# A change to a kernel

A Trainium2 kernel in raw Bass. Each change is traced through the code before it is run; then its result is given, and at the end why.

## The inputs

From the reference program:

~~~python
kernel_name = 'mk_adaln_ffn_d1_seqx_r8_3a8685'
~~~

The reference program's inputs, by name, type and shape:

~~~text
x: float32 [32, 32, 512]
itok_B_0_23: int32 [32]
L0_cond_W: float32 [512, 512]
L0_cond_b: float32 [512]
L0_cond_lora_As: float32 [32, 512, 16]
L0_cond_lora_Bs: float32 [32, 16, 512]
L0_ffn_router_w: float32 [512, 16]
L0_ffn_router_b: float32 [16]
L0_ffn_router_bias: float32 [16]
L0_ffn_ew1: float32 [16, 512, 128]
L0_ffn_eb1: float32 [16, 128]
L0_ffn_ew2: float32 [16, 512, 128]
L0_ffn_eb2: float32 [16, 128]
L0_ffn_ew3: float32 [16, 128, 512]
L0_ffn_eb3: float32 [16, 512]
L0_ffn_sw1: float32 [512, 256]
L0_ffn_sb1: float32 [256]
L0_ffn_sw2: float32 [512, 256]
L0_ffn_sb2: float32 [256]
L0_ffn_sw3: float32 [256, 512]
L0_ffn_sb3: float32 [512]
~~~

## The kernel

This version passes the check below. Parts that the changes do not touch are left out, as marked.

~~~python
from contextlib import ExitStack
import concourse.bass as bass
from concourse import mybir
# ... lines 4 to 9 stand in the diff
P = 128
SEQS, SEQ_LEN, DIM = 32, 32, 512
T = SEQS * SEQ_LEN
TILES = T // P
KC = DIM // P
SLOTS, RANK = 32, 16
LORA_SCALE = 32 / RANK
SEQ_PER_GROUP = P // RANK
GROUPS_L = SEQS * RANK // P
# ... lines 19 to 24 stand in the diff
W12 = KC * 2 * INTER
IC = SHARED // P
HALF = T // 2
XCHUNKS = GROUPS_L + 1
WARM_UP = 16
SHARED_OUT = TILES - 1
BIG = 3.0e38
UNROLL = 4
XT_RING = 4
EXPERTS_PER_LOAD = 4
ARENA_KIB = 180
LOOP_END = BLOCKS - BLOCKS % UNROLL
# ... lines 37 to 42 stand in the diff
    xt_rows = nc.dram_tensor("xt_rows", (T, DIM), F32, kind="Internal").ap()
    y_rows = nc.dram_tensor("y_rows", (K * T + BLOCKS * P, DIM), F32, kind="Internal").ap()
    with ExitStack() as ctx:
        def sb(name, shape, dt=F32):
            return ctx.enter_context(nc.sbuf_tensor(name, shape, dt))
        def sem(name):
            return ctx.enter_context(nc.semaphore(name))
        bank = [ctx.enter_context(nc.psum_tensor(f"bank{i}", [P, 512], F32)) for i in range(8)]
# ... lines 51 to 54 left out
        rb_sb = sb("rb_sb", [P, E])
        rbias_sb = sb("rbias_sb", [P, E])
        sb12_sb = sb("sb12_sb", [P, 2, IC])
# ... lines 58 to 66 left out
        yg_sb = at(0, "yg_sb", [P, TILES, K, DIM])
# ... lines 68 to 75 left out
        x_sb = at(112, "x_sb", [P, TILES, DIM])
# ... lines 77 to 83 left out
        sw3_raw = at(144, "sw3_raw", [P, IC, DIM])
        sw3_split = at(148, "sw3_h", [P, IC, DIM], F32R), at(144, "sw3_l", [P, IC, DIM], F32R)
# ... lines 86 to 89 left out
        onehot_off = at(152, "onehot_off", [P, K * TILES, P], F32R)
        hsT_sb = at(160, "hsT_sb", [P, IC, T])
        hsT_split = at(152, "hsT_h", [P, IC, T], F32R), at(160, "hsT_l", [P, IC, T], F32R)
        blk_tok = at(168, "blk_tok", [P, K * TILES, BPAD], F32R)
        blk_hit = at(172, "blk_hit", [P, K * TILES, BPAD])
        selpos = at(170, "selpos", [P, K, TILES, E])
        xg_sb = at(168, "xg_sb", [P, 4, DIM])
# ... lines 97 to 115 stand in the diff
        lora_row = sb("lora_row", [P, GROUPS_L], I32)
        lg = sb("lg", [P, TILES, E])
        lgs = sb("lgs", [P, TILES, E])
# ... lines 119 to 139 stand in the diff
        eid_f = sb("eid_f", [1, BPAD])
        top_f = sb("top_f", [1, 1])
        nused = sb("nused", [1, 1], I32)
        ngroups = sb("ngroups", [1, 1], I32)
        nused_even = sb("nused_even", [1, 1], I32)
        even16 = sb("even16", [1, 1])
# ... lines 146 to 157 stand in the diff
        slot_no = sb("slot_no", [P, BPAD])
        seq_in, small_in, x_in, b12_in, sw3_in = (
            sem("seq_in"), sem("small_in"), sem("x_in"), sem("b12_in"), sem("sw3_in"))
        condW_in = [sem(f"condW_in{k}") for k in range(KC)]
        xT_in = [sem(f"xT_in{c}") for c in range(XCHUNKS)]
        sw12_in, experts_in = sem("sw12_in"), sem("experts_in")
        lora_in = [sem(f"lora_in{g}") for g in range(GROUPS_L)]
        condW_hi, condW_done, rw_hi, rw_done = sem("condW_hi"), sem("condW_done"), sem("rw_hi"), sem("rw_done")
        xT_hi, xT_done, sw12_hi, sw12_done = sem("xT_hi"), sem("xT_done"), sem("sw12_hi"), sem("sw12_done")
        loraA_hi, loraA_done, loraB_hi, loraB_done = (
            sem("loraA_hi"), sem("loraA_done"), sem("loraB_hi"), sem("loraB_done"))
        lhT_hi, lhT_done, xtT_hi, xtT_done = sem("lhT_hi"), sem("lhT_done"), sem("xtT_hi"), sem("xtT_done")
        pool_step, consts_ready, consts_f = sem("pool_step"), sem("consts_ready"), sem("consts_f")
        lora_row_ready = sem("lora_row_ready")
        loraA_turned, lh_done, lh_masked = sem("loraA_turned"), sem("lh_done"), sem("lh_masked")
# ... lines 173 to 180 stand in the diff
            sem("left_ready"), sem("blk_hit_ready"), sem("blk_tok_ready"), sem("slot_row_ready"))
        slot_tok_ready, eid_ready, gate_ready, gateT_done, gateT_copied = (
            sem("slot_tok_ready"), sem("eid_ready"), sem("gate_ready"), sem("gateT_done"), sem("gateT_copied"))
        sh_gate_done, sh_up_done, sh_silu, sh_hidden = (
            sem("sh_gate_done"), sem("sh_up_done"), sem("sh_silu"), sem("sh_hidden"))
        gathered = [sem(f"gathered{s}") for s in range(4)]
        xg_turned, xgT_copied, a_done, pre_ready, act_ready, h_ready = (
            sem("xg_turned"), sem("xgT_copied"), sem("a_done"), sem("pre_ready"), sem("act_ready"), sem("h_ready"))
        h_turned, hT_copied, y_done, y_copied = sem("h_turned"), sem("hT_copied"), sem("y_done"), sem("y_copied")
        y_scattered = [sem(f"y_scattered{s}") for s in range(2)]
        shared_done, acc_shared, y_in = sem("shared_done"), sem("acc_shared"), [sem(f"y_in{i}") for i in range(TILES)]
        acc_done, out_stored = sem("acc_done"), sem("out_stored")
        def xt_place(i):
            return xt_ring[i % XT_RING // 2][:, i % 2, :]
# ... lines 195 to 201 stand in the diff
            return eng.value_load(eid[0:1, LOOP_AT:LOOP_AT + 1], min_val=FULL - UNROLL, max_val=LOOP_END - UNROLL)
        def blocks_left(eng):
            return eng.value_load(eid[0:1, LEFT_AT:LEFT_AT + 1], min_val=0, max_val=DRAINED)
        def each_group(eng, first, top, group):
# ... lines 206 to 221 left out
        def xT_chunk(c):
            return (0, slice(c * P, (c + 1) * P)) if c < 2 else (c - 1, slice(0, GT))
# ... lines 224 to 226 left out
        def _(sp):
# ... lines 228 to 242 left out
            sp.dma_start(rb_sb[:], router_b.partition_broadcast(P)).then_inc(small_in, 16)
            sp.dma_start(rbias_sb[:], router_bias.partition_broadcast(P)).then_inc(small_in, 16)
# ... lines 245 to 260 left out
            sp.wait_ge(sh_up_done, IC)
            sp.dma_start(b12_sb[:], b12.partition_broadcast(P)).then_inc(b12_in, 16)
            sp.wait_ge(sh_up_done, 2 * IC)
            for i in range(TILES):
                sp.wait_ge(y_copied, UNROLL + i)
                sp.dma_start(x_sb[:, i, :], x[i * P:(i + 1) * P, :]).then_inc(x_in, 16)
            sp.wait_ge(slot_row_ready, 1)
            even = sp.value_load(eid[0:1, EVEN_AT:EVEN_AT + 1], min_val=16 * FULL // 2, max_val=16 * (BLOCKS + 1) // 2)
            odd = sp.value_load(eid[0:1, ODD_AT:ODD_AT + 1], min_val=16 * FULL // 2, max_val=16 * BLOCKS // 2)
# ... lines 270 to 274 left out
            for i in range(TILES):
                sp.dma_start(yg_sb[:, i], y_rows[0:K * T, :].rearrange("(k i p) d -> i p k d", k=K, p=P)[i]
                             ).then_inc(y_in[i], 16)
            for n in range(TILES):
                i = out_order[n]
                sp.wait_ge(acc_done, n + 1)
                sp.dma_start(out[i * P:(i + 1) * P, :], x_sb[:, i, :]).then_inc(out_stored, 16)
            sp.wait_ge(out_stored, 16 * TILES)
        @block.gpsimd
        def _(pool):
            pool.iota(part_i[:], pattern=[[0, 1]], base=0, channel_multiplier=1).then_inc(consts_ready, 1)
            pool.iota(cols_i[:], pattern=[[1, P]], base=0, channel_multiplier=0).then_inc(consts_ready, 1)
            pool.iota(slot_no_i[:], pattern=[[P, BPAD]], base=0, channel_multiplier=1).then_inc(consts_ready, 1)
            pool.memset(ident[:], 0.0).then_inc(pool_step, 1)
# ... lines 289 to 302 stand in the diff
            def gather_lora(g):
                if g >= 2:
                    pool.wait_ge(loraA_turned, g - 1)
                    pool.wait_ge(loraB_done, g - 1)
                pool.indirect_dma_start(lora_raw[:, g % 2, :], None, lora,
                                        bass.IndirectOffsetOnAxis(ap=lora_row[:, g:g + 1], axis=0)).then_inc(lora_in[g], 16)
# ... lines 309 to 326 stand in the diff
                pool.wait_ge(xt_stored[s], 16 * TILES // XT_RING)
            def gather(b):
                if b >= 4:
                    pool.wait_ge(xg_turned, b - 3)
# ... lines 331 to 358 left out
            for i in range(SHARED_OUT):
                pool.wait_ge(scaled, K * (i + 1))
                pool.tensor_tensor(yg_sb[:, i, 0, :], yg_sb[:, i, 0, :], yg_sb[:, i, 1, :], ALU.add).then_inc(pair_added, 1)
        @block.scalar
        def _(act):
# ... lines 364 to 370 left out
            def hi_lora(g):
# ... lines 372 to 374 left out
                act.copy(loraA_split[0][:, g % 2], bank[5][:].rearrange("p (k r) -> p k r", k=KC)).then_inc(loraA_hi, 1)
# ... lines 376 to 381 left out
                    act.wait_ge(cond_done, 2 * g)
                act.copy(lhT_split[0][:], lhT_sb[:]).then_inc(lhT_hi, 1)
            def hi_xtT(i):
                act.wait_ge(xt_turned, i + 1)
# ... lines 386 to 391 stand in the diff
                hi_condW(k)
            hi_xT(1)
            hi_xT(2)
            hi_lora(0)
            hi_lhT(0)
            for i in range(TILES):
# ... lines 398 to 403 stand in the diff
                if i % 2 == 0 and g + 2 < XCHUNKS:
                    hi_xT(g + 2)
                if i == 1:
                    load_experts(act, 0, E // 2, w12_sb, w12)
                if i in (3, 4):
# ... lines 409 to 419 stand in the diff
                act.activation(sg_sb[:, u % 2, :], hidden_bank(u, 0)[:], ACT.Silu,
                               bias=sb12_sb[:, 0, u % IC:u % IC + 1]).then_inc(sh_silu, 1)
            def hi_hs(u):
# ... lines 423 to 428 stand in the diff
            for s in range(2):
# ... lines 430 to 437 stand in the diff
            def copy_xgT(b, s):
                act.wait_ge(xg_turned, b + 1)
                act.copy(xgT_sb[:, s % 2], bank[s % 2][:].rearrange("p (k t) -> p k t", k=KC)).then_inc(xgT_copied, 1)
# ... lines 441 to 443 left out
            def copy_hT(b, s):
                act.wait_ge(h_turned, b + 1)
                act.copy(hT_sb[:, s % 2, :], bank[4][:, 0:P]).then_inc(hT_copied, 1)
            def steps(b, s):
                copy_hT(b, s)
# ... lines 449 to 455 stand in the diff
            def group(b):
                for s in range(UNROLL):
                    steps(b + s, s)
# ... lines 459 to 464 left out
                        silu(top + (UNROLL + s + 1), s + 1)
            each_group(act, 0, top, group)
            drained(act, drain)
# ... lines 468 to 474 stand in the diff
            made = [0]
            def then(ins):
# ... lines 477 to 486 stand in the diff
            dve.wait_ge(seq_in, 16)
            then(dve.tensor_copy(slot_f[:], slot_i[:]))
            then(dve.tensor_scalar(slot_f2[:], slot_f[:], float(RANK), None, ALU.mult))
# ... lines 490 to 497 stand in the diff
            def lo_condW(k):
                dve.wait_ge(condW_hi, k + 1)
                rest(condW_split[1][:, k, :], condW_raw[:, k, :], condW_split[0][:, k, :], condW_done)
# ... lines 501 to 505 left out
            def lo_lora(g):
                dve.wait_ge(loraA_hi, g + 1)
                rest(loraA_split[1][:, g % 2], bank[5][:].rearrange("p (k r) -> p k r", k=KC),
# ... lines 509 to 511 left out
            def mask_lh(g):
                dve.wait_ge(lh_done, g + 1)
                dve.tensor_tensor(lhT_sb[:], bank[4][:, 0:GT], lmask[:].rearrange("p q r -> p (q r)"), ALU.mult
                                  ).then_inc(lh_masked, 1)
                dve.wait_ge(lhT_hi, g + 1)
                rest(lhT_split[1][:], lhT_sb[:], lhT_split[0][:], lhT_done)
            def lo_xtT(i):
                dve.wait_ge(xtT_hi, i + 1)
# ... lines 520 to 525 stand in the diff
                lo_condW(k)
            lo_xT(1)
            lo_xT(2)
            lo_lora(0)
            dve.wait_ge(consts_ready, 5)
# ... lines 531 to 534 left out
            rest(rw_split[:, :, 1, :], rw_raw[:], rw_split[:, :, 0, :], rw_done)
            for i in range(TILES):
                dve.wait_ge(cond_done, i + 1)
# ... lines 538 to 543 stand in the diff
                if i % 2 == 1 and g < GROUPS_L:
                    mask_lh(g)
                lo_xtT(i)
# ... lines 547 to 551 left out
            def hidden(u):
                dve.wait_ge(sh_up_done, u + 1)
                dve.wait_ge(sh_silu, u + 1)
                n, c = u // IC, u % IC
# ... lines 556 to 612 stand in the diff
            dve.tensor_tensor(blk_hit[:], blk_i[:].unsqueeze(2).to_broadcast([P, NJ, BPAD]),
                              cols_i[:, 0:BPAD].unsqueeze(1).to_broadcast([P, NJ, BPAD]), ALU.is_equal).then_inc(blk_hit_ready, 1)
            for j in range(0, NJ, NJ // 2):
# ... lines 616 to 634 stand in the diff
            then(dve.tensor_scalar(eid[0:1, LOOP_AT:LOOP_AT + 1], top_f[:], float(UNROLL), None, ALU.subtract))
            then(dve.tensor_scalar(eid[:, 0:BPAD], eid_f[:], float(E - 1), None, ALU.min))
            dve.wait_ge(left_ready, 1)
            dve.engine_nop().then_inc(eid_ready, 1)
            then(dve.tensor_scalar(slot_f32, slot_pair[:], float(K * T), None, ALU.add))
            then(dve.tensor_scalar(slot_empty, slot_pair[:], 0.0, None, ALU.is_equal))
            then(dve.tensor_tensor(slot_empty, slot_empty, slot_no[:], ALU.mult))
            then(dve.tensor_tensor(slot_row[:], slot_f32, slot_empty, ALU.add))
            then(dve.tensor_scalar(nused_even[:], nused[:], -2, None, ALU.bitwise_and))
# ... lines 644 to 651 stand in the diff
                dve.wait_ge(a_done, b + 1)
                dve.tensor_tensor(pre_sb[:, s % 2, :], bank[2 + s % 2][:, 0:2 * INTER],
                                  b12_sb[:, bass.ds(e * (2 * INTER), 2 * INTER)], ALU.add).then_inc(pre_ready, 1)
            def times_up(b, s):
                dve.wait_ge(act_ready, b + 1)
                dve.tensor_tensor(h_sb[:, s % 2, :], gl_sb[:, s % 2, :], pre_sb[:, s % 2, INTER:], ALU.mult).then_inc(h_ready, 1)
            def copy_y(b, s):
# ... lines 659 to 661 left out
                dve.tensor_copy(y_sb[:, s % 2, :], bank[5 + s % 2][:]).then_inc(y_copied, 1)
            add_bias(0, 0)
            times_up(0, 0)
            for b in range(UNROLL):
# ... lines 666 to 669 left out
                n, c = b // IC, b % IC
                unit = (slice(None), c, slice(n * HALF, (n + 1) * HALF))
                rest(hsT_split[1][unit], hsT_sb[unit], hsT_split[0][unit], hs_done)
                if b < IC:
# ... lines 674 to 690 left out
            def add_shared(i):
                dve.wait_ge(shared_done, i + 1)
                dve.tensor_tensor(x_sb[:, i, :], x_sb[:, i, :], shared_bank(i)[:], ALU.add).then_inc(acc_shared, 1)
            def add_experts(i):
                if i < SHARED_OUT:
                    dve.wait_ge(pair_added, i + 1)
                    dve.wait_ge(acc_shared, i + 1)
                    dve.tensor_tensor(x_sb[:, i, :], x_sb[:, i, :], yg_sb[:, i, 0, :], ALU.add).then_inc(acc_done, 1)
                    return
                dve.wait_ge(y_in[i], 16)
# ... lines 701 to 707 stand in the diff
                ins.then_inc(acc_done, 1)
            for i in range(TILES):
                add_shared(i)
# ... lines 711 to 722 left out
        def _(pe):
            def product(out, a, b, start, stop):
                for n, (p, q) in enumerate(((0, 0), (0, 1), (1, 0))):
                    mm = pe.matmul(out, a[p], b[q], start=(start and n == 0), stop=(stop and n == 2))
                return mm
# ... lines 728 to 739 left out
            def turn_lora(g):
                pe.wait_ge(lora_in[g], 16)
                for k in range(KC):
                    mm = pe.transpose(bank[5][:, k * P:(k + 1) * P], lora_raw[:, g % 2, k * P:(k + 1) * P], ident[:])
                mm.then_inc(loraA_turned, 1)
            def lora_h(g):
                pe.wait_ge(loraA_done, g + 1)
                pe.wait_ge(xT_done, g + 2)
                for k in range(KC):
                    mm = product(bank[4][:, 0:GT], [part[:, g % 2, k, :] for part in loraA_split],
                                 [part[:, k, :] for part in xT_split[g]],
                                 start=(k == 0), stop=(k == KC - 1))
                mm.then_inc(lh_done, 1)
# ... lines 753 to 759 left out
            def turn_xt(i):
                pe.wait_ge(xt_ready, i + 1)
                if i >= 2:
                    pe.wait_ge(xtT_done, i - 1)
                for k in range(KC):
                    mm = pe.transpose(bank[2 + i % 2][:, k * P:(k + 1) * P], xt_place(i)[:, k * P:(k + 1) * P], ident[:])
# ... lines 766 to 771 stand in the diff
                    pe.matmul(bank[6][:, 2 * i * E:2 * (i + 1) * E], hi[:, k, t:t + P],
# ... lines 773 to 785 stand in the diff
                    if last == KC:
                        mm.then_inc((sh_gate_done, sh_up_done)[m], 1)
            pe.wait_ge(consts_ready, 4)
            for _ in range(WARM_UP):
                pe.transpose(bank[7][:, 0:P], ident[:], ident[:])
# ... lines 791 to 795 left out
            for i in range(TILES):
# ... lines 797 to 804 left out
                if i >= TILES - 2:
                    shared_up(0, (0,), (i - TILES + 2) * KC // 2, (i - TILES + 3) * KC // 2)
# ... lines 807 to 814 left out
                    pe.wait_ge(rw_done, 1)
                if i >= 1:
                    logits(i - 1)
# ... lines 818 to 837 stand in the diff
                    pe.wait_ge(onehots_ready, j // TILES + 1)
# ... lines 839 to 848 stand in the diff
                    mm.then_inc(gateT_done, 1)
            def turn_xg(b, s):
                pe.wait_ge(gathered[s % 4], ((b - s % 4) + 4) * 4)
                for k in range(KC):
                    mm = pe.transpose(bank[s % 2][:, k * P:(k + 1) * P], xg_sb[:, s % 4, k * P:(k + 1) * P], ident[:])
                mm.then_inc(xg_turned, 1)
            def expert_of(b):
                return pe.value_load(eid[0:1, bass.ds(b, 1)], min_val=0, max_val=E - 1)
            def up(b, s, e, first, last):
                if first == 0:
                    pe.wait_ge(xgT_copied, b + 1)
                for k in range(first, last):
                    mm = pe.matmul(bank[2 + s % 2][:, 0:2 * INTER], xgT_sb[:, s % 2, k, :],
                                   w12_sb[:, bass.ds(e * W12 + k * 2 * INTER, 2 * INTER)],
                                   start=(k == 0), stop=(k == KC - 1))
                if last == KC:
                    mm.then_inc(a_done, 1)
            def turn_h(b, s):
                pe.wait_ge(h_ready, b + 1)
                pe.transpose(bank[4][:, 0:P], h_sb[:, s % 2, :], ident[:]).then_inc(h_turned, 1)
            def down(b, s):
                e = expert_of(b)
# ... lines 871 to 873 left out
                pe.matmul(bank[5 + s % 2][:], hT_sb[:, s % 2, :], w3_sb[:, bass.ds(e * DIM, DIM)],
                          start=True, stop=True).then_inc(y_done, 1)
            def steps(b, s):
                e = expert_of(b + 1)
                up(b + 1, s + 1, e, 0, KC // 2)
                turn_h(b, s)
# ... lines 880 to 893 stand in the diff
            def group(b):
                for s in range(UNROLL):
                    steps(b + s, s)
            def drain(n):
                for s in range(n):
                    b = top + (UNROLL + s)
                    if s + 1 < n:
                        e = expert_of(b + 1)
                        up(b + 1, s + 1, e, 0, KC // 2)
                    turn_h(b, s)
                    if s + 2 < n:
                        turn_xg(b + 2, s + 2)
                    if s + 1 < n:
                        up(b + 1, s + 1, e, KC // 2, KC)
# ... lines 908 to 915 left out
            pe.wait_ge(sw3_done, IC)
            pe.wait_ge(hs_done, 2 * IC)
            for i in range(TILES):
                if i >= 4:
                    pe.wait_ge(acc_shared, i - 3)
                for c in range(IC):
# ... lines 922 to 925 left out
def kernel(x, itok_B_0_23, L0_cond_W, L0_cond_b, L0_cond_lora_As, L0_cond_lora_Bs, L0_ffn_router_w,
# ... lines 927 to 934 left out
    xf = np.asarray(x).reshape(T, DIM)
    w12 = np.concatenate([np.asarray(L0_ffn_ew1), np.asarray(L0_ffn_ew2)], axis=-1)
    w12 = w12.reshape(E, KC, P, 2 * INTER).transpose(0, 2, 1, 3).reshape(E, P, W12)
    laid = {
        "x": xf,
        "xT": xf.T.reshape(KC, P, T),
        "seq_slot": np.repeat(np.asarray(itok_B_0_23), RANK).reshape(GROUPS_L, P).T,
        "condWT": np.asarray(L0_cond_W).T.reshape(KC, P, DIM),
# ... lines 943 to 953 left out
        "sb12": np.stack([np.asarray(L0_ffn_sb1).reshape(IC, P).T, np.asarray(L0_ffn_sb2).reshape(IC, P).T], axis=1),
# ... lines 955 to 962 left out
    args.append(nc.dram_tensor("out_0", (T, DIM), F32, kind="ExternalOutput").ap())
# ... lines 964 to 966 left out
~~~

## The check

Each version is built for the chip and then run in the instruction-level simulator with its race detector on. The run must end, and the outputs must be finite and agree with the reference within bounds. A version can fail by a data race, a semaphore race, a deadlock, NaN or inf, wrong values, a read of memory that it has not written, or a refusal by the build. The simulator fills memory that was never written with NaN and refuses most reads of bytes that still belong to an earlier tile.

## Change 1, to the kernel above

~~~diff
--- before.py
+++ after.py
@@ -4,6 +4,8 @@
 F32 = mybir.dt.float32
 F32R = mybir.dt.float32r
 I32 = mybir.dt.int32
+U32 = mybir.dt.uint32
+BF16 = mybir.dt.bfloat16
 ALU = mybir.AluOpType
 ACT = mybir.ActivationFunctionType
 AX = mybir.AxisListType
@@ -19,6 +21,8 @@
 GT = T // GROUPS_L
 E, INTER, SHARED = 16, 128, 256
 GROUPS, PER_GROUP, LIM, K = 4, 4, 2, 2
+PAIRS = 4
+TOP = 8
 BLOCKS = (K * T + E * (P - 1)) // P
 FULL = K * T // P
 BPAD = 32
@@ -37,6 +41,7 @@
 DRAINED = BLOCKS - LOOP_END
 LOOP_AT, LEFT_AT, EVEN_AT, ODD_AT = range(BPAD, BPAD + 4)
 assert E // 2 == TILES == 2 * GROUPS_L
+assert K <= LIM and 2 * PAIRS == TILES and P == 1 << 7
 assert LOOP_END == 28 and DRAINED == UNROLL - 1 == 3 and FULL % UNROLL == 0
 def program(nc, x, xT, seq_slot, condWT, cond_b, lora, router_w, router_b, router_bias,
             w12, b12, w3, b3s, sw12, sb12, sw3, out):
@@ -97,19 +102,16 @@
         sg_sb = at(176, "sg_sb", [P, 2, HALF])
         ident = sb("ident", [P, P])
         ones = sb("ones", [P, P])
-        upper_r = sb("upper_r", [P, P], F32R)
-        ones_r = sb("ones_r", [P, P], F32R)
+        upper_b = sb("upper_b", [P, P], BF16)
+        ones_b = sb("ones_b", [P, P], BF16)
         lmask = sb("lmask", [P, SEQ_PER_GROUP, SEQ_LEN])
         tri16 = sb("tri16", [P, E, E])
-        tri4 = sb("tri4", [P, GROUPS, GROUPS])
         cols_i = sb("cols_i", [P, P], I32)
         cols = sb("cols", [P, P])
         part_i = sb("part_i", [P, 1], I32)
         part16_i = sb("part16_i", [P, 1], I32)
         part16 = sb("part16", [P, 1])
         slot_no_i = sb("slot_no_i", [P, BPAD], I32)
-        thr = sb("thr", [P, TILES])
-        desc = sb("desc", [P, E])
         slot_i = sb("slot_i", [P, GROUPS_L], I32)
         slot_f = sb("slot_f", [P, GROUPS_L])
         slot_f2 = sb("slot_f2", [P, GROUPS_L])
@@ -119,21 +121,18 @@
         ex = sb("ex", [P, TILES, E])
         sc = sb("sc", [P, TILES, E])
         sc1 = sb("sc1", [P, TILES, E])
+        best = sb("best", [P, TILES, TOP])
+        best_at = sb("best_at", [P, TILES, TOP], U32)
         tmp = sb("tmp", [P, TILES, E])
         red = sb("red", [P, TILES])
         red2 = sb("red2", [P, TILES])
-        gmax = sb("gmax", [P, TILES, GROUPS])
-        gcmp = sb("gcmp", [P, TILES, GROUPS, GROUPS])
-        geq = sb("geq", [P, TILES, GROUPS, GROUPS])
-        gpen = sb("gpen", [P, TILES, GROUPS])
         sel = sb("sel", [P, K, TILES, E])
-        val = sb("val", [P, K, TILES])
-        chosen = sb("chosen", [P, TILES, E], F32R)
+        chosen = sb("chosen", [P, TILES, E], BF16)
         gate = sb("gate", [P, TILES, E + 1])
         gateT = sb("gateT", [E + 1, T])
-        cnt = sb("cnt", [P, E])
+        padded_i = sb("padded_i", [P, E], I32)
+        padded = sb("padded", [P, E], I32)
         ncmp = sb("ncmp", [P, E, E])
-        nblk = sb("nblk", [P, E])
         base = sb("base", [P, E])
         ends = sb("ends", [P, E])
         ecmp = condb_sb[0:1, :].rearrange("p (b e) -> p b e", e=E)
@@ -146,12 +145,12 @@
         eid = sb("eid", [1, BPAD + 4], I32)
         rows_stored = sem("rows_stored")
         rank = lgs
-        pos = sb("pos", [P, K * TILES])
         pos_i = sb("pos_i", [P, K * TILES], I32)
         off_i = sb("off_i", [P, K * TILES], I32)
         blk_i = sb("blk_i", [P, K * TILES], I32)
         spent = ex[:].rearrange("p i e -> p (i e)")
-        slot_f32, slot_empty, pair_row = spent[:, 0:BPAD], spent[:, BPAD:2 * BPAD], spent[:, 2 * BPAD:2 * BPAD + K * TILES]
+        slot_f32, slot_empty = spent[:, 0:BPAD], spent[:, BPAD:2 * BPAD]
+        pair_row = sb("pair_row", [P, K * TILES])
         slot_pair = sb("slot_pair", [P, BPAD], I32)
         slot_tok = sb("slot_tok", [P, BPAD], I32)
         slot_row = sb("slot_row", [P, BPAD], I32)
@@ -173,8 +172,8 @@
         cond_done, xt_ready, xt_turned = sem("cond_done"), sem("xt_ready"), sem("xt_turned")
         xt_stored = [sem(f"xt_stored{s}") for s in range(XT_RING)]
         logits_done, shifted, exp_done, dve_step = sem("logits_done"), sem("shifted"), sem("exp_done"), sem("dve_step")
-        chosen_ready, ranks_done, onehots_ready, slots_done = (
-            sem("chosen_ready"), sem("ranks_done"), sem("onehots_ready"), sem("slots_done"))
+        chosen_ready, counts_done, ranks_done, onehots_ready, slots_done = (
+            sem("chosen_ready"), sem("counts_done"), sem("ranks_done"), sem("onehots_ready"), sem("slots_done"))
         hs_hi, hs_done, sw3_hi, sw3_done = sem("hs_hi"), sem("hs_done"), sem("sw3_hi"), sem("sw3_done")
         ahead_read, scaled, pair_added = sem("ahead_read"), sem("scaled"), sem("pair_added")
         left_ready, blk_hit_ready, blk_tok_ready, slot_row_ready = (
@@ -195,7 +194,7 @@
         def cond_bank(i):
             return bank[(0, 1, 7)[i % 3]]
         def hidden_bank(u, m):
-            return bank[((7, 0), (2, 3), (1, 5), (7, 0))[u][m]]
+            return bank[((7, 0), (2, 3), (1, 5), (7, 6))[u][m]]
         def shared_bank(i):
             return bank[(7, 0, 1, 2)[i % 4]]
         def last_group(eng):
@@ -289,14 +288,13 @@
             pool.memset(lmask[:], LORA_SCALE).then_inc(pool_step, 1)
             pool.memset(ones[:], 1.0).then_inc(pool_step, 1)
             pool.memset(tri16[:], 1.0).then_inc(pool_step, 1)
-            pool.memset(tri4[:], 1.0).then_inc(pool_step, 1)
-            pool.wait_ge(pool_step, 5)
+            pool.wait_ge(pool_step, 4)
             pool.affine_select(out=ident[:], in_=ident[:], compare_op=ALU.not_equal, fill=1.0, base=0,
                                pattern=[[-1, P]], channel_multiplier=1).then_inc(consts_ready, 1)
             pool.affine_select(out=lmask[:], in_=lmask[:], compare_op=ALU.is_ge, fill=0.0, base=0,
                                pattern=[[-RANK, SEQ_PER_GROUP], [0, SEQ_LEN]],
                                channel_multiplier=1).then_inc(pool_step, 1)
-            pool.wait_ge(pool_step, 6)
+            pool.wait_ge(pool_step, 5)
             pool.affine_select(out=lmask[:], in_=lmask[:], compare_op=ALU.is_ge, fill=0.0, base=RANK - 1,
                                pattern=[[RANK, SEQ_PER_GROUP], [0, SEQ_LEN]],
                                channel_multiplier=-1).then_inc(consts_ready, 1)
@@ -309,18 +307,16 @@
             pool.wait_ge(lora_row_ready, 1)
             gather_lora(0)
             gather_lora(1)
-            pool.affine_select(out=upper_r[:], in_=ones[:], compare_op=ALU.is_gt, fill=0.0, base=0,
+            pool.affine_select(out=upper_b[:], in_=ones[:], compare_op=ALU.is_gt, fill=0.0, base=0,
                                pattern=[[1, P]], channel_multiplier=-1).then_inc(consts_ready, 1)
-            pool.tensor_copy(ones_r[:], ones[:]).then_inc(consts_ready, 1)
+            pool.tensor_copy(ones_b[:], ones[:]).then_inc(consts_ready, 1)
             pool.affine_select(out=tri16[:], in_=tri16[:], compare_op=ALU.is_gt, fill=0.0, base=0,
                                pattern=[[1, E], [-1, E]], channel_multiplier=0).then_inc(consts_ready, 1)
-            pool.affine_select(out=tri4[:], in_=tri4[:], compare_op=ALU.is_gt, fill=0.0, base=0,
-                               pattern=[[1, GROUPS], [-1, GROUPS]], channel_multiplier=0).then_inc(consts_ready, 1)
             gather_lora(2)
             gather_lora(3)
             by_block = [P, K * TILES, BPAD]
             pool.wait_ge(blk_hit_ready, 1)
-            pool.tensor_tensor(blk_tok[:], blk_hit[:], pair_row.unsqueeze(2).to_broadcast(by_block), ALU.mult
+            pool.tensor_tensor(blk_tok[:], blk_hit[:], pair_row[:].unsqueeze(2).to_broadcast(by_block), ALU.mult
                                ).then_inc(blk_tok_ready, 1)
             pool.wait_ge(slot_tok_ready, 1)
             for s in range(XT_RING):
@@ -386,6 +382,10 @@
                 n, t = i * P // HALF, i * P % HALF
                 act.copy(xtT_split[n][0][:, :, t:t + P],
                          bank[2 + i % 2][:].rearrange("p (k t) -> p k t", k=KC)).then_inc(xtT_hi, 1)
+            def exps(q):
+                tiles = slice(2 * q, 2 * q + 2)
+                act.wait_ge(shifted, q + 1)
+                act.activation(ex[:, tiles], lgs[:, tiles], ACT.Exp).then_inc(exp_done, 1)
             hi_condW(0)
             hi_xT(0)
             for k in range(1, KC):
@@ -398,6 +398,8 @@
                 g = i // 2 + 1
                 if i % 2 == 0 and g < GROUPS_L:
                     hi_lora(g)
+                if i in (3, 5, 7):
+                    exps((i - 3) // 2)
                 if i % 2 == 1 and g < GROUPS_L:
                     hi_lhT(g)
                 hi_xtT(i)
@@ -409,11 +411,10 @@
                     if i == 3:
                         act.wait_ge(sw12_in, 16)
                     act.copy(sw12_split[0][:, i - 3], sw12_raw[:, i - 3]).then_inc(sw12_hi, 1)
-            act.wait_ge(shifted, 1)
-            act.activation(ex[:], lgs[:], ACT.Exp).then_inc(exp_done, 1)
+            exps(PAIRS - 1)
             for s in range(2, XT_RING):
                 act.wait_ge(xt_stored[s], 16 * TILES // XT_RING)
-            for u in range(2 * IC):
+            def gate_silu(u):
                 act.wait_ge(sh_gate_done, u + 1)
                 if u >= 2:
                     act.wait_ge(sh_hidden, u - 1)
@@ -423,6 +424,8 @@
                 act.wait_ge(sh_hidden, u + 1)
                 n, c = u // IC, u % IC
                 act.copy(hsT_split[0][:, c, n * HALF:(n + 1) * HALF], hsT_sb[:, c, n * HALF:(n + 1) * HALF]).then_inc(hs_hi, 1)
+            for u in range(3):
+                gate_silu(u)
             act.wait_ge(slots_done, 1)
             hi_hs(0)
             hi_hs(1)
@@ -430,8 +433,7 @@
                 act.wait_ge(xt_stored[s], 16 * TILES // XT_RING)
             act.wait_ge(sw3_in, 16)
             act.copy(sw3_split[0][:], sw3_raw[:]).then_inc(sw3_hi, 1)
-            hi_hs(2)
-            hi_hs(3)
+            gate_silu(3)
             for n in range(2):
                 act.wait_ge(gateT_done, n + 1)
                 act.copy(gateT[:, n * 512:(n + 1) * 512], bank[(4, 2)[n]][0:E + 1, :]).then_inc(gateT_copied, 1)
@@ -449,7 +451,9 @@
                 copy_xgT(b + 2, s + 2)
                 silu(b + 1, s + 1)
             copy_xgT(0, 0)
+            hi_hs(2)
             copy_xgT(1, 1)
+            hi_hs(3)
             silu(0, 0)
             act.wait_ge(eid_ready, 1)
             top = last_group(act)
@@ -468,7 +472,7 @@
             for i in range(SHARED_OUT):
                 act.wait_ge(y_in[i], 16)
                 for k in range(K):
-                    act.activation(yg_sb[:, i, k, :], yg_sb[:, i, k, :], ACT.Copy, scale=val[:, k, i:i + 1]
+                    act.activation(yg_sb[:, i, k, :], yg_sb[:, i, k, :], ACT.Copy, scale=best[:, i, k:k + 1]
                                    ).then_inc(scaled, 1)
         @block.vector
         def _(dve):
@@ -477,10 +481,10 @@
                 made[0] += 1
                 ins.then_inc(dve_step, 1)
                 dve.wait_ge(dve_step, made[0])
-            def over_tiles(ap):
-                return ap.unsqueeze(1).to_broadcast([P, TILES, E])
-            def over_experts(ap):
-                return ap.unsqueeze(2).to_broadcast([P, TILES, E])
+            def over_tiles(ap, n=TILES):
+                return ap.unsqueeze(1).to_broadcast([P, n, E])
+            def over_experts(ap, n=TILES):
+                return ap.unsqueeze(2).to_broadcast([P, n, E])
             dve.wait_ge(consts_ready, 3)
             then(dve.tensor_scalar(part16_i[:], part_i[:], RANK - 1, None, ALU.bitwise_and))
             then(dve.tensor_copy(part16[:], part16_i[:]))
@@ -490,8 +494,7 @@
             dve.tensor_scalar(lora_row[:], slot_f2[:], part16[:, 0:1], None, ALU.add).then_inc(lora_row_ready, 1)
             then(dve.tensor_copy(cols[:], cols_i[:]))
             then(dve.tensor_copy(slot_no[:], slot_no_i[:]))
-            then(dve.tensor_scalar(thr[:], cols[:, 0:TILES], float(P), None, ALU.mult))
-            then(dve.tensor_scalar(desc[:], cols[:, 0:E], -1.0, float(E), ALU.mult, ALU.add))
+            then(dve.tensor_scalar(pair_row[:], slot_no[:, 0:K * TILES], float(-K * T), None, ALU.add))
             dve.memset(gate[:, :, E:E + 1], 1.0).then_inc(consts_f, 1)
             def rest(lo, whole, hi, made_sem):
                 dve.tensor_tensor(lo, whole, hi.bitcast(F32), ALU.subtract).then_inc(made_sem, 1)
@@ -520,6 +523,33 @@
                 n, t = i * P // HALF, i * P % HALF
                 rest(xtT_split[n][1][:, :, t:t + P], bank[2 + i % 2][:].rearrange("p (k t) -> p k t", k=KC),
                      xtT_split[n][0][:, :, t:t + P], xtT_done)
+            logit_parts = bank[6][:, 0:TILES * 2 * E].rearrange("p (i m e) -> p i m e", m=2, e=E)
+            def shift_logits(q):
+                tiles = slice(2 * q, 2 * q + 2)
+                dve.wait_ge(logits_done, q + 1)
+                then(dve.tensor_tensor(lg[:, tiles], logit_parts[:, tiles, 0, :], over_tiles(rb_sb[:], 2), ALU.add))
+                then(dve.tensor_tensor(lg[:, tiles], logit_parts[:, tiles, 1, :], lg[:, tiles], ALU.add))
+                then(dve.tensor_reduce(red[:, tiles], lg[:, tiles], AX.X, ALU.max))
+                dve.tensor_tensor(lgs[:, tiles], lg[:, tiles], over_experts(red[:, tiles], 2), ALU.subtract).then_inc(shifted, 1)
+            def choose(q):
+                tiles = slice(2 * q, 2 * q + 2)
+                dve.wait_ge(exp_done, q + 1)
+                then(dve.tensor_reduce(red[:, tiles], ex[:, tiles], AX.X, ALU.add))
+                then(dve.reciprocal(red2[:, tiles], red[:, tiles]))
+                then(dve.tensor_tensor(tmp[:, tiles], ex[:, tiles], over_experts(red2[:, tiles], 2), ALU.mult))
+                then(dve.tensor_tensor(sc[:, tiles], tmp[:, tiles], over_tiles(rbias_sb[:], 2), ALU.add))
+                for i in range(2 * q, 2 * q + 2):
+                    made[0] += 1
+                    dve.max(best[:, i], sc[:, i]).then_inc(dve_step, 1)
+                dve.wait_ge(dve_step, made[0])
+                for i in range(2 * q, 2 * q + 2):
+                    made[0] += 1
+                    dve.max_index(best_at[:, i], best[:, i], sc[:, i]).then_inc(dve_step, 1)
+                dve.wait_ge(dve_step, made[0])
+                by_pick = [P, K, 2, E]
+                then(dve.tensor_tensor(sel[:, :, tiles], best_at[:, tiles, 0:K].rearrange("p i k -> p k i").unsqueeze(3).to_broadcast(by_pick),
+                                       cols_i[:, 0:E].unsqueeze(1).unsqueeze(1).to_broadcast(by_pick), ALU.is_equal))
+                dve.tensor_tensor(chosen[:, tiles], sel[:, 0, tiles], sel[:, 1, tiles], ALU.add).then_inc(chosen_ready, 1)
             lo_condW(0)
             lo_xT(0)
             for k in range(1, KC):
@@ -538,6 +568,10 @@
                 if i >= XT_RING:
                     dve.wait_ge(xt_stored[i % XT_RING], 16 * (i // XT_RING))
                 dve.tensor_tensor(xt_place(i), cond_bank(i)[:], condb_sb[:], ALU.add).then_inc(xt_ready, 1)
+                if i in (3, 5, 7):
+                    shift_logits((i - 3) // 2)
+                if i in (4, 6):
+                    choose((i - 4) // 2)
                 g = i // 2 + 1
                 if i % 2 == 0 and g < GROUPS_L:
                     lo_lora(g)
@@ -556,57 +590,21 @@
                 dve.scalar_tensor_tensor(out=hsT_sb[:, c, n * HALF:(n + 1) * HALF], in0=hidden_bank(u, 1)[:],
                                          scalar=sb12_sb[:, 1, c:c + 1], in1=sg_sb[:, u % 2, :],
                                          op0=ALU.add, op1=ALU.mult).then_inc(sh_hidden, 1)
-            dve.wait_ge(consts_ready, 9)
-            dve.wait_ge(logits_done, 1)
-            parts = bank[6][:, 0:TILES * 2 * E].rearrange("p (i m e) -> p i m e", m=2, e=E)
-            then(dve.tensor_tensor(lg[:], parts[:, :, 0, :], over_tiles(rb_sb[:]), ALU.add))
-            then(dve.tensor_tensor(lg[:], parts[:, :, 1, :], lg[:], ALU.add))
-            then(dve.tensor_reduce(red[:], lg[:], AX.X, ALU.max))
-            dve.tensor_tensor(lgs[:], lg[:], over_experts(red[:]), ALU.subtract).then_inc(shifted, 1)
-            dve.wait_ge(exp_done, 1)
-            then(dve.tensor_reduce(red[:], ex[:], AX.X, ALU.add))
-            then(dve.reciprocal(red2[:], red[:]))
-            then(dve.tensor_tensor(tmp[:], ex[:], over_experts(red2[:]), ALU.mult))
-            then(dve.tensor_tensor(sc[:], tmp[:], over_tiles(rbias_sb[:]), ALU.add))
-            then(dve.tensor_reduce(gmax[:], sc[:].rearrange("p i (g m) -> p i g m", m=PER_GROUP), AX.X, ALU.max))
-            pair = [P, TILES, GROUPS, GROUPS]
-            mine, other = gmax[:].unsqueeze(3).to_broadcast(pair), gmax[:].unsqueeze(2).to_broadcast(pair)
-            then(dve.tensor_tensor(gcmp[:], other, mine, ALU.is_gt))
-            then(dve.tensor_tensor(geq[:], other, mine, ALU.is_equal))
-            then(dve.tensor_tensor(geq[:], geq[:], tri4[:].unsqueeze(1).to_broadcast(pair), ALU.mult))
-            then(dve.tensor_tensor(gcmp[:], gcmp[:], geq[:], ALU.add))
-            then(dve.tensor_reduce(gpen[:], gcmp[:], AX.X, ALU.add))
-            then(dve.tensor_scalar(gpen[:], gpen[:], float(LIM), -BIG, ALU.is_ge, ALU.mult))
-            then(dve.tensor_tensor(sc1[:].rearrange("p i (g m) -> p i g m", m=PER_GROUP),
-                                   sc[:].rearrange("p i (g m) -> p i g m", m=PER_GROUP),
-                                   gpen[:].unsqueeze(3).to_broadcast([P, TILES, GROUPS, PER_GROUP]), ALU.add))
-            for k in range(K):
-                then(dve.tensor_reduce(val[:, k, :], sc1[:], AX.X, ALU.max))
-                then(dve.tensor_tensor(tmp[:], sc1[:], over_experts(val[:, k, :]), ALU.is_equal))
-                then(dve.tensor_tensor(tmp[:], tmp[:], over_tiles(desc[:]), ALU.mult))
-                then(dve.tensor_reduce(red[:], tmp[:], AX.X, ALU.max))
-                then(dve.tensor_tensor(sel[:, k], over_tiles(desc[:]), over_experts(red[:]), ALU.is_equal))
-                if k == 0:
-                    then(dve.scalar_tensor_tensor(out=sc1[:], in0=sel[:, 0], scalar=-BIG, in1=sc1[:],
-                                                  op0=ALU.mult, op1=ALU.add))
-            dve.tensor_tensor(chosen[:], sel[:, 0], sel[:, 1], ALU.add).then_inc(chosen_ready, 1)
-            then(dve.tensor_scalar(pair_row, slot_no[:, 0:K * TILES], float(-K * T), None, ALU.add))
+            choose(PAIRS - 2)
+            shift_logits(PAIRS - 1)
+            choose(PAIRS - 1)
             hidden(0)
-            hidden(1)
+            dve.wait_ge(counts_done, 1)
+            then(dve.tensor_scalar(padded_i[:], bank[6][:, TILES * 2 * E:TILES * 2 * E + E], float(P - 1), None, ALU.add))
+            then(dve.tensor_scalar(padded[:], padded_i[:], -P, None, ALU.bitwise_and))
+            dve.wait_ge(consts_ready, 8)
+            then(dve.tensor_tensor(ncmp[:], padded[:].unsqueeze(1).to_broadcast([P, E, E]), tri16[:], ALU.mult))
+            then(dve.tensor_reduce(base[:], ncmp[:], AX.X, ALU.add))
             dve.wait_ge(ranks_done, 1)
-            then(dve.tensor_reduce(cnt[:], bank[4][:, P:2 * P].rearrange("p (i e) -> p e i", e=E), AX.X, ALU.add))
-            cmp8 = [P, E, TILES]
-            then(dve.tensor_tensor(ncmp[:, :, 0:TILES], cnt[:].unsqueeze(2).to_broadcast(cmp8),
-                                   thr[:].unsqueeze(1).to_broadcast(cmp8), ALU.is_gt))
-            then(dve.tensor_reduce(nblk[:], ncmp[:, :, 0:TILES], AX.X, ALU.add))
-            then(dve.tensor_tensor(ncmp[:], nblk[:].unsqueeze(1).to_broadcast([P, E, E]), tri16[:], ALU.mult))
-            then(dve.tensor_reduce(base[:], ncmp[:], AX.X, ALU.add))
-            then(dve.scalar_tensor_tensor(out=rank[:], in0=over_tiles(base[:]), scalar=float(P),
-                                          in1=bank[4][:, 0:P].rearrange("p (i e) -> p i e", e=E),
-                                          op0=ALU.mult, op1=ALU.add))
+            then(dve.tensor_tensor(rank[:], bank[4][:, 0:P].rearrange("p (i e) -> p i e", e=E), over_tiles(base[:]), ALU.add))
             then(dve.tensor_tensor(selpos[:], sel[:], rank[:].unsqueeze(1).to_broadcast([P, K, TILES, E]), ALU.mult))
-            then(dve.tensor_reduce(pos[:], selpos[:].rearrange("p k i e -> p (k i) e"), AX.X, ALU.add))
-            then(dve.tensor_copy(pos_i[:], pos[:]))
+            with nc.allow_low_precision(reason="positions are whole numbers below 2 ** 13"):
+                then(dve.tensor_reduce(pos_i[:], selpos[:].rearrange("p k i e -> p (k i) e"), AX.X, ALU.add))
             then(dve.tensor_scalar(blk_i[:], pos_i[:], P.bit_length() - 1, None, ALU.arith_shift_right))
             then(dve.tensor_scalar(off_i[:], pos_i[:], P - 1, None, ALU.bitwise_and))
             NJ = K * TILES
@@ -616,19 +614,19 @@
                 by_offset = [P, NJ // 2, P]
                 dve.tensor_tensor(onehot_off[:, j:j + NJ // 2], off_i[:, j:j + NJ // 2].unsqueeze(2).to_broadcast(by_offset),
                                   cols_i[:].unsqueeze(1).to_broadcast(by_offset), ALU.is_equal).then_inc(onehots_ready, 1)
-            then(dve.tensor_tensor(tmp[:], sel[:, 0], over_experts(val[:, 0, :]), ALU.mult))
-            then(dve.tensor_tensor(sc1[:], sel[:, 1], over_experts(val[:, 1, :]), ALU.mult))
+            then(dve.tensor_tensor(tmp[:], sel[:, 0], over_experts(best[:, :, 0]), ALU.mult))
+            then(dve.tensor_tensor(sc1[:], sel[:, 1], over_experts(best[:, :, 1]), ALU.mult))
             dve.tensor_tensor(gate[:, :, 0:E], tmp[:], sc1[:], ALU.add).then_inc(gate_ready, 1)
+            hidden(1)
             dve.wait_ge(slots_done, 1)
             then(dve.tensor_copy(slot_pair[:], bank[6][:, 0:BPAD]))
             dve.tensor_scalar(slot_tok[:], slot_pair[:], T - 1, None, ALU.bitwise_and).then_inc(slot_tok_ready, 1)
             hidden(2)
-            hidden(3)
-            then(dve.tensor_tensor(ends[:], base[:], nblk[:], ALU.add))
+            then(dve.tensor_tensor(ends[:], base[:], padded[:], ALU.add))
             then(dve.tensor_tensor(ecmp, ends[0:1, :].unsqueeze(1).to_broadcast([1, BPAD, E]),
-                                   cols[0:1, 0:BPAD].unsqueeze(2).to_broadcast([1, BPAD, E]), ALU.is_le))
+                                   slot_no[0:1, 0:BPAD].unsqueeze(2).to_broadcast([1, BPAD, E]), ALU.is_le))
             then(dve.tensor_reduce(eid_f[:], ecmp, AX.X, ALU.add))
-            then(dve.tensor_copy(nused[:], ends[0:1, E - 1:E]))
+            then(dve.tensor_scalar(nused[:], ends[0:1, E - 1:E], 1.0 / P, None, ALU.mult))
             dve.tensor_scalar(eid[0:1, LEFT_AT:LEFT_AT + 1], nused[:], DRAINED, None, ALU.bitwise_and).then_inc(left_ready, 1)
             then(dve.tensor_scalar(ngroups[:], nused[:], LOOP_END, None, ALU.bitwise_and))
             then(dve.tensor_copy(top_f[:], ngroups[:]))
@@ -644,8 +642,9 @@
             then(dve.tensor_copy(even16[:], nused_even[:]))
             then(dve.tensor_scalar(even16[:], even16[:], 8.0, None, ALU.mult))
             then(dve.tensor_copy(eid[0:1, ODD_AT:ODD_AT + 1], even16[:]))
-            dve.scalar_tensor_tensor(out=eid[0:1, EVEN_AT:EVEN_AT + 1], in0=ends[0:1, E - 1:E], scalar=16.0,
+            dve.scalar_tensor_tensor(out=eid[0:1, EVEN_AT:EVEN_AT + 1], in0=ends[0:1, E - 1:E], scalar=16.0 / P,
                                      in1=even16[:], op0=ALU.mult, op1=ALU.subtract).then_inc(slot_row_ready, 1)
+            hidden(3)
             dve.wait_ge(b12_in, 16)
             def add_bias(b, s):
                 e = dve.value_load(eid[0:1, bass.ds(b, 1)], min_val=0, max_val=E - 1)
@@ -701,7 +700,7 @@
                 dve.wait_ge(acc_shared, i + 1)
                 for k in range(K):
                     ins = dve.scalar_tensor_tensor(out=x_sb[:, i, :], in0=yg_sb[:, i, k, :],
-                                                   scalar=val[:, k, i:i + 1], in1=x_sb[:, i, :],
+                                                   scalar=best[:, i, k:k + 1], in1=x_sb[:, i, :],
                                                    op0=ALU.mult, op1=ALU.add)
                     if k < K - 1:
                         then(ins)
@@ -766,6 +765,8 @@
                 mm.then_inc(xt_turned, 1)
             def logits(i):
                 pe.wait_ge(xtT_done, i + 1)
+                if i % 2 == 0 and i >= 2:
+                    pe.wait_ge(shifted, i // 2)
                 n, t = i * P // HALF, i * P % HALF
                 hi, lo = xtT_split[n]
                 for k in range(KC):
@@ -773,13 +774,15 @@
                               rw_split[:, k].rearrange("p m e -> p (m e)"), start=(k == 0), stop=False)
                     mm = pe.matmul(bank[6][:, 2 * i * E:(2 * i + 1) * E], lo[:, k, t:t + P],
                                    rw_split[:, k, 0, :], start=False, stop=(k == KC - 1))
-                if i == TILES - 1:
+                if i % 2 == 1:
                     mm.then_inc(logits_done, 1)
             def shared_up(u, parts=(0, 1), first=0, last=KC):
                 n, c = u // IC, u % IC
                 if u == 3 and first == 0 and parts[0] == 0:
                     pe.wait_ge(sh_hidden, 1)
                 for m in parts:
+                    if u == 3 and m == 1:
+                        pe.wait_ge(slot_tok_ready, 1)
                     for k in range(first, last):
                         mm = product(hidden_bank(u, m)[:], [part[:, m, k, c * P:(c + 1) * P] for part in sw12_split],
                                      [part[:, k, :] for part in xtT_split[n]], start=(k == 0), stop=(k == KC - 1))
@@ -818,20 +821,22 @@
             shared_up(0, (1,), 0, KC // 2)
             logits(TILES - 1)
             shared_up(0, (1,), KC // 2, KC)
-            shared_up(1)
-            shared_up(2, (0,))
-            pe.wait_ge(chosen_ready, 1)
-            pe.wait_ge(consts_ready, 9)
-            flat = chosen[:].rearrange("p i e -> p (i e)")
-            pe.matmul(bank[4][:, 0:P], upper_r[:], flat, start=True, stop=False)
+            shared_up(1, (0,))
+            pe.wait_ge(chosen_ready, PAIRS)
+            pe.wait_ge(consts_ready, 8)
+            counts = bank[6][:, TILES * 2 * E:TILES * 2 * E + E]
+            for i in range(TILES):
+                mm = pe.matmul(counts, ones_b[:], chosen[:, i, :], start=(i == 0), stop=(i == TILES - 1))
+            mm.then_inc(counts_done, 1)
+            pe.matmul(bank[4][:, 0:P], upper_b[:], chosen[:].rearrange("p i e -> p (i e)"), start=True, stop=False)
             for i in range(TILES - 1):
                 n = TILES - 1 - i
-                pe.matmul(bank[4][:, (i + 1) * E:P], ones_r[:], chosen[:, i, :].unsqueeze(1).to_broadcast([P, n, E]),
-                          start=False, stop=(i == TILES - 2))
-            pe.matmul(bank[4][:, P:2 * P], ones_r[:], flat, start=True, stop=True).then_inc(ranks_done, 1)
-            shared_up(2, (1,))
-            shared_up(3, (0,))
-            shared_up(3, (1,), 0, KC // 2)
+                mm = pe.matmul(bank[4][:, (i + 1) * E:P], ones_b[:], chosen[:, i, :].unsqueeze(1).to_broadcast([P, n, E]),
+                               start=False, stop=(i == TILES - 2))
+            mm.then_inc(ranks_done, 1)
+            shared_up(1, (1,))
+            shared_up(2, (0,))
+            shared_up(2, (1,), 0, KC // 2)
             pe.wait_ge(blk_tok_ready, 1)
             for j in range(K * TILES):
                 if j % TILES == 0:
@@ -839,10 +844,11 @@
                 mm = pe.matmul(bank[6][:, 0:BPAD], onehot_off[:, j, :], blk_tok[:, j, :],
                                start=(j == 0), stop=(j == K * TILES - 1))
             mm.then_inc(slots_done, 1)
-            shared_up(3, (1,), KC // 2, KC)
+            shared_up(2, (1,), KC // 2, KC)
+            shared_up(3)
             pe.wait_ge(consts_f, 1)
             pe.wait_ge(gate_ready, 1)
-            pe.wait_ge(sh_hidden, 2)
+            pe.wait_ge(sh_silu, 2)
             for i in range(TILES):
                 mm = pe.transpose(bank[(4, 2)[i // 4]][0:E + 1, (i % 4) * P:(i % 4 + 1) * P], gate[:, i, :], ident[:])
                 if i % 4 == 3:
@@ -880,14 +886,18 @@
                 turn_xg(b + 2, s + 2)
                 up(b + 1, s + 1, e, KC // 2, KC)
                 down(b, s)
-            pe.wait_ge(sh_hidden, 4)
+            pe.wait_ge(sh_silu, 3)
             pe.wait_ge(slot_tok_ready, 1)
             pe.wait_ge(gateT_copied, 2)
             turn_xg(0, 0)
-            turn_xg(1, 1)
             pe.wait_ge(eid_ready, 1)
             pe.wait_ge(experts_in, 16 * ((E + E // 2) // EXPERTS_PER_LOAD + E // 2 // 2))
-            up(0, 0, expert_of(0), 0, KC)
+            pe.wait_ge(sh_hidden, 2)
+            e0 = expert_of(0)
+            up(0, 0, e0, 0, KC // 2)
+            turn_xg(1, 1)
+            up(0, 0, e0, KC // 2, KC)
+            pe.wait_ge(sh_hidden, 4)
             for b in range(UNROLL):
                 steps(b, b)
             top = last_group(pe)
~~~

### Trace

1. Hunks in order.
- New names U32, BF16, PAIRS=4, TOP=8, one assert.
- upper/ones become bf16. tri4, thr, desc, the group buffers, val, cnt, nblk and pos are removed. New buffers: best, best_at (U32), padded_i, padded (I32), pair_row. chosen becomes bf16.
- New semaphore counts_done. hidden_bank(3,1) moves from bank 0 to bank 6.
- Pool: pool_step waits become 4 and 5, and there is one fewer consts_ready increment.
- ACT: exps(q) per tile pair, gate_silu split 0..2 then 3, hi_hs(2) and hi_hs(3) moved, scale from best.
- DVE: shift_logits and choose inside the tile loop; counts from bank 6 columns 256:272; pos_i reduced in I32; hidden(1) and hidden(3) moved; ends in row units.
- PE: logits waits on shifted; counts matmuls; shared_up reordered; several waits changed.

2. Counts. The assert holds: 2<=2, 8==8, 128. Pool memsets are ident, lmask, ones and tri16, giving pool_step 4; the first lmask select gives 5. consts_ready: 3 iotas, ident, lmask = 5, then upper_b, ones_b, tri16 = 8. Both `consts_ready, 8` waits are reachable and need all eight.

3. Bank 6 during logits. PE logits(i-1) runs at trip i. logits_done increments after logits 1, 3, 5, 7. shift_logits(q) waits for q+1. logits(2) waits `shifted` 1, logits(4) waits 2, logits(6) waits 3, so PE writes never overlap the reads of shift q. logits(3) follows logits(2) and precedes logits_done 2. `start=True` clears bits but not data, and each tile's group closes before the next starts. The counts matmuls wait `chosen_ready, PAIRS`, which comes after shift(3).

4. Cycle in the tile loop? DVE trip 3: xt_ready reaches 4, then shift(0) needs logits(1), at PE trip 2, which needs xtT_done 2 from DVE trip 1. That is met. logits(2) at PE trip 3 needs shifted 1, which DVE trip 3 gives after cond_done 4. Lines 797-804, where PE raises cond_done, are left out. The rotation of three cond banks points to cond running ahead of logits, and logits is the last printed item of the trip. ACT trip 3: exps(0) waits shifted 1, then hi_lhT(2) and hi_xtT(3). DVE shift(0) precedes mask_lh and lo_xtT(3), so ACT is released. DVE trip 4: choose(0) needs exp_done 1, given at ACT trip 3. Trips 5 and 7 repeat this: shift(2) needs logits(5) at PE trip 6, which needs xtT_done 6 from DVE trip 5. After the loop come choose(2) (exp_done 3, ACT trip 7), shift(3) (logits(7), xtT_done 8), then exps(3) and choose(3). No cycle among the printed lines.

5. DVE neighbours. shift(q) writes red[:, tiles] and its last instruction reads it. choose(q) rewrites it only after exp_done q+1, which follows shifted q+1. Different q values use disjoint slices. rb_sb and rbias_sb arrive on small_in, and the first read is now at trip 3. The small_in wait lies in lines left out. condb_sb is read at trip 0, so some load wait precedes the loop body. Whether it covers rb_sb is not printed.

6. Selection values. The old code kept the best LIM=2 groups by maximum and then took the top 2. The group of the best expert ranks first. The second best expert is either in that group or is the maximum of the second-ranked group. With K<=LIM the global top 2 is therefore identical, except for exact ties. best_at is U32 and is compared with I32 cols_i. The Trainium skill does not say whether the builder accepts mixed integer dtypes or 16-element max inputs, so this stays an open refusal risk.

7. Counts and positions. bf16 holds 0/1 exactly and accumulation is fp32. padded_i = count+127, an exact integer; `& -128` rounds up to whole blocks. base sums earlier experts in rows, so rank = within-expert rank + base matches the old base*128 + rank. pos_i stays below 4096. ends <= slot_no[0,b] = 128b matches the old ends <= b. nused = ends/128 is exact, and 16/128*ends = 16*nused. ncmp multiplies I32 by fp32, as the passing `slot_pair` to float lines convert in fp32; the values are small and exact. pair_row reads slot_no after a `then`, and Pool reads it after blk_hit_ready.

8. Counts read against the slot matmuls in bank 6. DVE reads columns 256:272 under `then`, well before blk_hit_ready. PE's slot matmuls wait blk_tok_ready. shared_up(3,1) writes bank 6 only after `slot_tok_ready` 1, which follows the bank 6 copy into slot_pair. Bank 4 ranks: the last mask_lh read is at trip 5, before chosen_ready 4.

9. Shared units. The PE order is u0 (banks 7, 0), u1 gate (bank 2), u1 up (bank 3), u2 gate (bank 1), u2 up (bank 5), u3 (banks 7, 6). Bank 2 was last read by lo_xtT(6) and bank 3 by lo_xtT(7); logits(7) waits xtT_done 8 before both. Bank 1 held cond tile 7, already consumed. u3's gate into bank 7 waits sh_hidden 1, which follows silu(0). DVE hidden(1) needs sh_up_done 2, raised before PE's blk_tok wait. ACT gate_silu(2) waits sh_hidden 1, from hidden(0), and reuses sg slot 0 safely. gate_silu(3) waits sh_hidden 2. hidden(2) follows slot_tok_ready and needs u2 up, which comes after slots_done with no wait. No cycle.

10. gateT transposes into banks 4 and 2. Bank 4's rank read precedes gate_ready. Bank 2's reader is silu(1), closed by `pe.wait_ge(sh_silu, 2)`. hidden(1) reads bank 3 only.

11. Prologue. turn_xg(0) writes bank 0, which hidden(0) read. sh_silu 3 implies sh_hidden 1. up(0) writes bank 2 after gateT_copied 2. turn_xg(1) writes bank 1, whose reader silu(2) is covered by sh_silu 3. steps(0) writes banks 3, 4, 0 and 5 after sh_hidden 4. down(1) writes bank 6, which hidden(3) read, and the same wait covers it. ACT order: copy_xgT(0), hi_hs(2), copy_xgT(1), hi_hs(3), silu(0). turn_xg(1) follows half of up(0), which needs xgT_copied 1. hidden(3) needs sh_silu 4, issued before the gateT copies, and u3 up, already issued. eid_ready precedes hidden(3). No cycle.

12. Arena aliases. hsT_sb at offset 160 overlaps the upper half of onehot_off (152, 8 KiB, so it ends at 160): there is no overlap. hsT_h at 152 does overlap onehot_off. hi_hs follows `slots_done` on ACT for all four units. hsT_l aliases hsT_sb, and the wait before its `rest` is in lines left out. xgT_sb and w12_sb placements are also left out. up(0) waits sh_hidden 2, and eid_ready follows hidden(2), but an alias of xgT with shared inputs cannot be settled here. On PE, all shared_up matmuls precede turn_xg(0) and complete in order. spent aliases ex; it is written after choose(3)'s `then` steps.

13. Weighing. No printed line shows a certain fault. The riskiest new access is bank 6, shared by logits, counts, slots and u3's up product. It is closed by the `shifted`, `chosen_ready`, `blk_tok_ready`, `slot_tok_ready` and `sh_hidden, 4` waits. The remaining risks are builder refusal of the new dtype mixes and hidden alias or load waits. The forecast is a pass.

Verdict before the run: it passes the check (chance of passing: 62 in 100).

### Result

The version passed the check. It also gave the right result on a Trainium2 chip.

## Why change 1 passed

A near version failed with a data race:

~~~text
PsumBankConflict: PSUM bank conflict (core 0): PE WRITE(bank6) and the earlier DVE READ(bank6) both use PSUM bank 6, partitions 0-31, and nothing orders them: the earlier instruction is DVE instruction #39 and engine PE is only synchronized with DVE instructions through #37.
Prior Instruction I-1028 : DVE TensorTensor wait:S[dve_step]>=8 out=[dt.float32@lg_set:[[128, 128], [1, 32]]] in=[dt.float32@bank6_set+16:[[512, 128], [32, 2], [1, 16]], dt.float32@lg_set:[[128, 128], [1, 32]]] op=AluOpType.add  update:S[dve_step]++1
[cut]
~~~

From that version to this one:

~~~diff
--- before.py
+++ after.py
@@ -766,4 +766,6 @@
             def logits(i):
                 pe.wait_ge(xtT_done, i + 1)
+                if i % 2 == 0 and i >= 2:
+                    pe.wait_ge(shifted, i // 2)
                 n, t = i * P // HALF, i * P % HALF
                 hi, lo = xtT_split[n]
~~~

The tightest place is PSUM bank 6. The change moves the logit reads into the tile loop, so `shift_logits(q)` reads the bank while PE still has later tiles to write. The deciding rule is in the Trainium skill, "PSUM — Partial Sum Buffer": two engines on one bank and quadrant collide even at different addresses. The message applies the same rule.

`pe.wait_ge(shifted, i // 2)` keeps it right. `logits(2)`, `logits(4)` and `logits(6)` wait for `shifted` 1, 2 and 3. `shifted` rises on the last instruction of `shift_logits`, after both bank reads have been waited on through `then`. The odd tiles finish before `logits_done` releases their reader. The write after `shift_logits(3)` waits for `chosen_ready, PAIRS`.

The near version lacks that wait. I-1028 reads `bank6_set+16` as `[32, 2], [1, 16]`, columns 16:32 and 48:64, and adds `lg`. That is the second add of `shift_logits(0)`. The PE write is not named. It is likely `logits(2)`, columns 64:96, whose own wait `xtT_done` 3 comes from DVE trip 2, before the read at trip 3. The columns are disjoint and the bank is shared.

The old kernel needed no such wait, since `logits_done` rose only at `i == TILES - 1`. The near version on a chip: not run.

The trace in hindsight. Step 3 decided it: it ran the `shifted` waits as 1, 2, 3 for `logits(2)`, `logits(4)`, `logits(6)`.

Step 12's "overlaps the upper half of onehot_off" is false: onehot_off is 16 × 128 × 4 = 8192 bytes, 152 to 160 KiB, and hsT_sb starts at 160, as the same sentence concludes. Step 5's "the first read is now at trip 3" holds for rb_sb only; rbias_sb is first read in `choose(0)` at trip 4.

Step 4 guessed where `cond_done` rises; steps 5 and 12 rested on left-out waits and placements. The pass settles these for the check: no cycle, no race reported, and the build accepted the U32/I32 compare and 16-element `max`.

To carry over. When a change moves a PSUM read into a loop whose matmuls still write other columns of the same bank, check that each later matmul waits on a semaphore raised after that read completes. Disjoint columns in one bank and quadrant give no protection.
